# A change to a kernel

A Trainium2 kernel in raw Bass. Each change is traced through the code before it is run; then its result is given, and at the end why.

## The inputs

The reference program's inputs, by name, type and shape:

~~~text
x: float32 [6250, 256]
src: int32 [200000]
dst: int32 [200000]
L0_gnn_w1: float32 [256, 256]
L0_gnn_b1: float32 [256]
L0_gnn_g1: float32 [256]
L0_gnn_bt1: float32 [256]
L0_gnn_wg: float32 [512, 512]
L0_gnn_bg: float32 [512]
L0_gnn_gg: float32 [512]
L0_gnn_btg: float32 [512]
L0_gnn_w2: float32 [256, 512]
L0_gnn_b2: float32 [256]
L0_gnn_g2: float32 [256]
L0_gnn_bt2: float32 [256]
L0_ffn_Wr: float32 [256, 8]
L0_ffn_br: float32 [8]
L0_ffn_W1: float32 [8, 256, 256]
L0_ffn_b1: float32 [8, 256]
L0_ffn_g1: float32 [8, 256]
L0_ffn_be1: float32 [8, 256]
L0_ffn_m1: float32 [8, 256]
L0_ffn_v1: float32 [8, 256]
L0_ffn_W2: float32 [8, 256, 256]
L0_ffn_b2: float32 [8, 256]
L0_ffn_g2: float32 [8, 256]
L0_ffn_be2: float32 [8, 256]
L0_ffn_m2: float32 [8, 256]
L0_ffn_v2: float32 [8, 256]
L0_ffn_Wo: float32 [8, 256, 256]
L0_ffn_bo: float32 [8, 256]
~~~

## The kernel

This version passes the check below. Parts that the changes do not touch are left out, as marked.

~~~python
from contextlib import ExitStack
import numpy as np
import concourse.bass as bass
from concourse import mybir
F32 = mybir.dt.float32
F32R = mybir.dt.float32r
BF16 = mybir.dt.bfloat16
I32 = mybir.dt.int32
ALU = mybir.AluOpType
ACT = mybir.ActivationFunctionType
AXX = mybir.AxisListType.X
P = 128
N = 6250
C = 256
KC = C // P
E = 200000
NE = 8
NT = -(-N // P)
TPC = 7
NCH = NT // TPC
CW = TPC * P
NP = NT * P
TAIL = N - (NT - 1) * P
CUT = 512
PIECES = ((0, CUT), (CUT, CW - CUT))
LASTP = ((0, CUT), (CUT, CW - CUT - (NP - N)))
HW = CW // 2
NG = 7
GS = (8, 8, 6, 6, 6, 6, 6)
GO = tuple(sum(GS[:g]) for g in range(NG + 1))
STEPS = GO[NG]
ROUNDS = 34
WIN = ROUNDS * STEPS
NPE = 4
PSLOT = STEPS - NPE
PG = ROUNDS - 2
# ... lines 37 to 42 stand in the diff
IDB = 6
GM = 4
LASTW = E - (P - 1) * WIN
Q = WIN // 4
FIRSTG, BLOCKG = 3 * NG, 4
LOOKS = BLOCKG * NT
EARLY = 2 * NE + 5
NZ = 6
QUARTER = (0, 1, 3, 4)
PIECEW = 256
EPS = 1e-5
BN_EPS = 0.001
NEG = -1.0e37
# ... lines 56 to 60 left out
STEPN = NE * (NT // TPC)
assert NCH * TPC == NT and WIN * P >= E and (P - 1) * WIN < E and 4 * Q == WIN and PG * NPE == P and SLOTS * NG == NT
assert all(n % 2 == 0 for n in GS) and PSLOT % 2 == 0
assert BLOCKG == 4 and FIRSTG + LOOKS == NG * (PK - 1) and PK % 2 == 0 and PK >= 2 * NE
class Plan:
# ... lines 66 to 69 left out
    def region(self, *names_sizes):
        at, out = self.base, {}
        for name, size in names_sizes:
            out[name] = at
            at += -(-size // 64) * 64
            assert at <= self.top, (name, at, self.top)
        return out, at
    def at(self, name, shape, dtype, offset):
        return self.nc.alloc_sbuf_tensor_at(name, shape, dtype, offset=offset)
def build(nc, io):
    ctx = ExitStack()
    with ctx:
        plan = Plan(nc)
# ... lines 83 to 88 left out
        runs = nc.dram_tensor("runs", (N + P * WIN, C), F32, kind="Internal").ap()
        wsp = nc.dram_tensor("wsp", (NE, P, 2 * EW), F32, kind="Internal").ap()
        srcT_d = nc.dram_tensor("srcT_d", (PG, NPE * P), F32, kind="Internal").ap()
        MAT = KC * NP * 4
        small = [("ident", P * 4), ("vecs", 2048), ("stats", 4 * 2 * NCH * 6 * 4), ("fine", 2048),
                 ("pos", NT * 4)]
        common, free0 = plan.region(*small)
# ... lines 96 to 99 left out
        pos_i = plan.at("pos_i", [P, NT], I32, common["pos"])
        def sub(base, *names_sizes):
            at, out = base, {}
            for name, size in names_sizes:
                out[name] = at
                at += -(-size // 64) * 64
                assert at <= plan.top, (name, at, plan.top)
            return out
# ... lines 108 to 123 left out
        assert n <= 512
# ... lines 125 to 127 left out
        def bdv(name, j):
            a, k = der[name]
            return vecs[:, bass.ds(j + a, 1)]
        ps = ctx.enter_context(nc.psum_tensor("ps", [P, 8, 512], F32))
# ... lines 132 to 155 left out
        def windows(eng, tile, dram, s):
            full = dram[0:(P - 1) * WIN].rearrange("(p w) -> p w", w=WIN)
            eng.dma_start(tile[0:112, :], full[0:112, :]).then_inc(s, 16)
            eng.dma_start(tile[112:P - 1, :], full[112:P - 1, :]).then_inc(s, 16)
            eng.dma_start(tile[P - 1:P, 0:LASTW], dram[(P - 1) * WIN:E].rearrange("(a w) -> a w", a=1)).then_inc(s, 16)
        def tile_of(arr, c, t):
            return arr[:, bass.ds(c * TPC + t, 1), :].rearrange("p a n -> p (a n)")
        def layer_stats(dve, arr, c, s_done):
            for t in range(TPC):
                dve.bn_stats(st1[:, t, :], tile_of(arr, c, t))
            dve.drain()
            for t in range(TPC):
                dve.bn_aggr(mv1[:, t, :], st1[:, t, :])
            dve.drain()
            dve.sem_inc(s_done, 1)
        def layer_apply(act, out, arr, c):
# ... lines 172 to 178 stand in the diff
        zf = plan.at("zf", [P, NCH, 2, TPC, C], F32, places["gT"])
        ring = plan.at("ring", [P, STEPS, C], F32, places["zT"])
        src_i = plan.at("src_i", [P, WIN], I32, places["src"])
        pen = plan.at("pen", [P, WIN], F32, places["pen"])
        assert GM * CW == 2 * TPC * C and STEPS * C * 4 <= MAT == NT * C * 4
        def z_hi(c):
            return zhl[:, c, 0, :, :]
        def z_lo(c):
            return zhl[:, c, 1, :, :]
        def z_all(c):
            return zf[:, c, 1, :, :]
        def high_place(c):
            return places["gT"] + c * GM * CW * 4
        x_all = plan.at("x_all", [P, NT, C], F32, places["zT"])
        h0c = plan.at("h0c", [P, TPC, C], F32, high_place(0))
        h0h = [plan.at(f"h0h{j}", [P, KC, CW], F32R, high_place(2 + j)) for j in range(2)]
        h0l = [plan.at(f"h0l{j}", [P, KC, CW], F32R, high_place(4 + j)) for j in range(2)]
        def h0_of(c):
            return h0c[:] if c == 0 else x_all[:, c * TPC:(c + 1) * TPC, :]
        w1r = plan.at("w1r", [P, KC, C], F32, high_place(6))
# ... lines 199 to 205 stand in the diff
        junk = plan.at("junk", [P, Q], BF16, p2["junk"])
        dig = plan.at("dig", [P, WIN], I32, places["acc"])
        sel = plan.at("sel", [P, 2, P], BF16, p2["sel"])
        iof = plan.at("iof", [P, P], F32, p2["iof"])
        w_from = plan.at("w_from", [P, NT], F32, p2["from"])
        w_upto = plan.at("w_upto", [P, NT], F32, p2["upto"])
        next_i = plan.at("next_i", [P, 1], I32, p2["next"])
        iota = plan.at("iota_i", [P, P], I32, places["part_hi"])
# ... lines 214 to 221 stand in the diff
        dst_i = plan.at("dst_i", [P, WIN], I32, places["oh"])
        assert WIN * 4 <= SLOTS * NPE * P * 4 and WIN * 4 <= KC * NPE * P * 4 + PW * 4
        rowg = plan.at("rowg", [P, C], F32, high_place(6) + 3 * KC * C * 4)
        b1r = plan.at("b1r", [P, C], F32, places["oh"] + 6272)
        b1h = plan.at("b1h", [P, C], F32R, places["oh"] + 6272 + C * 4)
        bb = plan.at("bb", [P, C], F32R, places["oh"] + 6272 + 2 * C * 4)
        one2 = plan.at("one2", [P, P], F32R, places["oh"] + 6272 + 3 * C * 4)
        assert 6272 >= WIN * 4 and 6272 + 3 * C * 4 + P * 4 <= SLOTS * NPE * P * 4
        first_len = fine[:, 500:501]
        dst0 = fine[:, 501:502]
        dstz = fine[:, 502:503]
        dstn = fine[:, 503:504]
# ... lines 234 to 248 left out
        def bn_moments(dve, blocks, s_var):
# ... lines 250 to 252 left out
            dve.sem_inc(s_var, 1)
# ... lines 254 to 268 left out
        def rows(dram, c, last):
            return dram[bass.ds(c * CW, CW), :].rearrange("(t p) n -> p t n", p=P)
        with nc.Block() as block:
            @block.sync
            def _(sp):
                sp.dma_start(w1r[:], io["w1T"]).then_inc(s_w1, 16)
                sp.dma_start(rowg[:], io["rows"][0:1, :].rearrange("a n -> (a n)").partition_broadcast(P)).then_inc(s_rg, 16)
                sp.dma_start(x_all[:, 0:TPC, :], rows(io["x"], 0, False)).then_inc(s_x[0], 16)
                sp.dma_start(b1r[:], io["rows"][1:2, :].rearrange("a n -> (a n)").partition_broadcast(P)).then_inc(s_rb, 16)
                sp.dma_start(vecs[:, 0:nvec], io["vecs"]).then_inc(s_vec, 16)
                for c in range(1, NCH - 1):
                    sp.dma_start(x_all[:, c * TPC:(c + 1) * TPC, :], rows(io["x"], c, False)).then_inc(s_x[c], 16)
                a = (NCH - 1) * CW
                sp.wait_ge(s_zero, 1)
                sp.dma_start(x_all[:, NT - TPC:NT - 1, :],
                             io["x"][a:a + (TPC - 1) * P, :].rearrange("(t p) n -> p t n", p=P)).then_inc(s_x[NCH - 1], 16)
                sp.dma_start(x_all[0:TAIL, NT - 1, :], io["x"][N - TAIL:N, :]).then_inc(s_x[NCH - 1], 16)
# ... lines 286 to 299 left out
            def _(pool):
# ... lines 301 to 308 left out
                windows(pool, dst_i, io["dst"], s_dst)
                with nc.allow_non_contiguous_dma(reason="127 single elements, once"):
                    pool.dma_start(next_i[0:P - 1, :], bass.AP(io["dst"].tensor, WIN, [[WIN, P - 1], [1, 1]])).then_inc(s_dst, 16)
                windows(pool, src_i, io["src"], s_src)
                pool.memset(ones[:], 1.0).then_inc(s_idn, 1)
                pool.memset(zr[:], 0.0)
                pool.iota(iota[:], pattern=[[1, P]], base=0, channel_multiplier=0)
                pool.iota(node_i[:], pattern=[[P, NT]], base=0, channel_multiplier=1)
# ... lines 317 to 353 left out
            def _(dve):
                dve.memset(x_all[96:P, NT - 1, :], 0.0).then_inc(s_zero, 1)
# ... lines 356 to 361 left out
                def norm(c):
# ... lines 363 to 368 left out
                    dve.sem_inc(s_rs, 1)
# ... lines 370 to 372 left out
                def penalties():
                    dve.wait_ge(s_dst, 64)
                    dve.tensor_tensor(pen[:, 1:WIN], dst_i[:, 1:WIN], dst_i[:, 0:WIN - 1], ALU.not_equal)
                    dve.memset(pen[:, 0:1], 1.0)
                    dve.tensor_copy(dst0, dst_i[:, 0:1])
                    dve.drain()
                    dve.tensor_scalar(pen[:], pen[:], NEG, None, ALU.mult)
# ... lines 380 to 388 left out
                def table(t, mask):
                    dve.tensor_scalar(dig[:], dst_i[:], mask, None, ALU.bitwise_and)
                    dve.drain()
                    dve.tensor_copy(t[:, :, 0:Q], dig[:].rearrange("p (b n) -> p b n", n=Q))
# ... lines 393 to 401 left out
                dve.sem_inc(s_w1s, 1)
# ... lines 403 to 443 left out
            def _(pe):
# ... lines 445 to 453 left out
                def mm(c):
                    pe.wait_ge(s_lo, c + 1)
                    if c:
                        pe.wait_ge(s_z, c)
                    for t in range(TPC):
                        o, cols = banks(4, 4)[:, t * C:(t + 1) * C], slice(t * P, (t + 1) * P)
                        pe.matmul(o, one2[:], bb[:], start=True, stop=False)
                        r = three(pe, o, [((h0h[c % 2][:, k, cols], h0l[c % 2][:, k, cols]), (w1h[:, k, :], w1l[:, k, :])) for k in range(KC)],
                                  False, True)
                    r.then_inc(s_Z, 1)
                turn(0)
                turn(1)
                pe.wait_ge(s_wl, 1)
                pe.wait_ge(s_bb, 1)
                for c in range(NCH):
# ... lines 469 to 475 stand in the diff
        assert places["part_hi"] == places["part"] + PW * 4 and 2 * PW * 4 >= 3 * 512 * 4
        assert places["zT"] + STEPS * C * 4 + 512 * 4 + PIECEW * 4 <= places["gT"]
        wah = plan.at("wah", [P, KC, 512], F32R, places["part"])
        wa_at = (places["zT"] + STEPS * C * 4, places["part"] + KC * 512 * 4)
        war = [plan.at(f"war{k}", [P, 512], F32, at) for k, at in enumerate(wa_at)]
        wal = [plan.at(f"wal{k}", [P, 512], F32R, at) for k, at in enumerate(wa_at)]
        wbq = plan.at("wbq", [P, PIECEW], F32, places["zT"] + STEPS * C * 4 + 512 * 4)
        part_hi = plan.at("part_hi", [P, PW], F32R, places["part_hi"])
        srcTs = plan.at("srcTs", [P, P], F32, places["part"])
        ahead = plan.at("ahead", [P, P], F32, p2["ids"])
        wrap = plan.at("wrap", [P, P], F32, p2["ids"] + P * 4)
        accT = plan.at("accT", [P, KC, NPE * P], F32, places["acc"])
        zs_at = (places["oh"], p2["tab"], places["oh"] + 2 * KC * CUT * 4)
        assert zs_at[2] + 2 * KC * CUT * 4 <= places["part"] and zs_at[1] + 2 * KC * CUT * 4 <= p2["ids"]
        zs = [plan.at(f"zs{j}", [P, 2, KC, CUT], F32R, at) for j, at in enumerate(zs_at)]
        w = sub(places["oh"], ("tailT", KC * P * 4), ("scan", KC * P * 4), ("fix", C * 4), ("rowx", 3 * P * 4))
# ... lines 492 to 495 left out
        fixi = plan.at("fixi", [P, 1], I32, p2["fixi"])
        s_g = [sem(f"s_g{k}") for k in range(NG)]
        s_st = [sem(f"s_st{k}") for k in range(NG)]
        s_ids, s_ch, s_cp, s_from, s_sel, s_win, s_half, s_count, s_sums, s_prev, s_ends = (sem("s_" + k) for k in "ids ch cp from sel win half count sums prev ends".split())
        s_accS, s_back = sem("s_accS"), sem("s_back")
        s_ohd, s_oha, s_ohf, s_ab, s_pe, s_acc0, s_idp = sem("s_ohd"), sem("s_oha"), sem("s_ohf"), sem("s_ab"), sem("s_pe"), sem("s_acc0"), sem("s_idp")
        s_tt, s_tst, s_tev, s_zh, s_zl, s_srcf, s_srcT, s_srcS, s_srcD = sem("s_tt"), sem("s_tst"), sem("s_tev"), sem("s_zh"), sem("s_zl"), sem("s_srcf"), sem("s_srcT"), sem("s_srcS"), sem("s_srcD")
        s_row, s_c4, s_c5, s_c6, s_c7, s_p2d = (sem(f"s_c{k}_") for k in range(6))
        s_wa, s_wbq, s_wd, s_bgx, s_wah, s_wal, s_A, s_aev = (sem("s2_" + k) for k in "wa wbq wd bgx wah wal A aev".split())
        s_fsd = sem("s_fsd")
        s_part, s_xh, s_xl, s_xs = sem("s_part"), sem("s_xhi"), sem("s_xlo"), sem("s_xst")
        NPIECE = 2 * NCH
        ND, NA = NG * len(BD), NG * len(BA)
        def run_rows(step, n):
            return runs[N:, :].rearrange("(p w) n -> p (w n)", w=WIN)[:, bass.ds(step * C, n * C)]
        def rounds(body):
            for i in range(ROUNDS):
                body(i, i % 2, (i // 2, i % 2) if i < 2 * NE else None)
        def piece_of(n):
            a, w = PIECES[n % 2]
            return n // 2, a, w
        def turned(n, k):
# ... lines 518 to 523 stand in the diff
            return PSLOT // 2 * (i - 1) + p
        def gathered(i, g):
            return 16 * sum(by_pool(j, g) for j in range(i + 1))
        with nc.Block() as block:
            @block.gpsimd
            def _(pool):
                for i in range(ROUNDS):
                    for g in range(NG):
                        if i:
                            pool.wait_ge(s_st[g], 16 * i)
                        for k in range(GO[g], GO[g] + by_pool(i, g)):
                            if i and (k - GO[g]) % 4 == 0:
                                pool.wait_ge(s_ch, STEPS * i + k - LEAD)
                            pool.indirect_dma_start(ring[:, k, :], None, runs[0:N, :],
                                                    bass.IndirectOffsetOnAxis(ap=src_i[:, STEPS * i + k:STEPS * i + k + 1], axis=0)
                                                    ).then_inc(s_g[g], 16)
            @block.scalar
            def _(act):
                def picks_out(i):
                    two = (4, 2)[i % 2]
                    act.wait_ge(s_acc0, i + 1)
                    act.activation(accT[:].rearrange("p k n -> p (k n)"), banks(two, 2), ACT.Copy).then_inc(s_accS, 1)
                def result(i):
                    two = (4, 2)[(i - 1) % 2]
                    act.wait_ge(s_st[NG - 1], 16 * i)
                    act.wait_ge(s_ch, STEPS * i + 1)
                    act.wait_ge(s_back, i)
# ... lines 551 to 561 stand in the diff
                        return
                    J = pair(i, k // 2)
                    if k in GO:
                        act.wait_ge(s_g[GO.index(k)], gathered(i, GO.index(k)))
                    if J >= 2:
                        i0, p0 = divmod(J - 2, PSLOT // 2)
                        act.wait_ge(s_ch, STEPS * (i0 + 1) + 2 * p0 + 2)
                    act.activation(ps[:, RAWB[J % 2], :], ring[:, k:k + 2, :].rearrange("p s n -> p (s n)"), ACT.Copy).then_inc(s_cp, 1)
                def high(i):
                    wait(act, s_part, 16 * i + 16)
                    act.activation(part_hi[:], part[:], ACT.Copy).then_inc(s_xh, 1)
                def late_high():
                    act.wait_ge(s_wd, 4)
# ... lines 575 to 577 left out
                def hots(i, h, g):
                    raws = range(GO[g], GO[g + 1], 2)
                    (a, b), (c,) = BA
# ... lines 581 to 590 left out
                def numbers(i, h):
                    wait(act, s_ids, 16 * i + 16)
                    act.activation(ps[:, IDB, :], ids[:, bass.ds(h, 1), :].rearrange("p a n -> p (a n)"), ACT.Copy).then_inc(s_idp, 1)
                def body(i, h, piece):
# ... lines 595 to 603 left out
                    if i == EARLY + 5:
# ... lines 605 to 612 left out
                for c in range(NCH):
                    act.activation(z_hi(c), z_all(c), ACT.Copy).then_inc(s_zh, 1)
# ... lines 615 to 618 left out
                for i in range(PK):
# ... lines 620 to 626 left out
                def sums(n, m):
                    c, a, w = piece_of(n)
                    act.wait_ge(s_A, GM * n + m + 1)
                    act.activation(gT[:, c, m, a:a + w], ps[:, 4 + m, 0:w], ACT.Identity, bias=dv("bgx", m)).then_inc(s_aev, 1)
                picks_out(PK - 1)
                result(PK)
                act.wait_ge(s_count, NT)
# ... lines 634 to 643 left out
            def _(sp):
# ... lines 645 to 647 left out
                def columns(i, h):
                    sp.dma_start(ids[:, bass.ds(h, 1), :].rearrange("p a n -> p (a n)"),
                                 srcT_d[bass.ds(i, 1), :].rearrange("a n -> (a n)").partition_broadcast(P)).then_inc(s_ids, 16)
                def store(i, g):
                    wait(sp, s_ch, STEPS * i + GO[g + 1])
                    sp.dma_start(run_rows(STEPS * i + GO[g], GS[g]),
                                 ring[:, GO[g]:GO[g + 1], :].rearrange("p s n -> p (s n)")).then_inc(s_st[g], 16)
                def fetch(i, q, h):
                    if i:
                        wait(sp, s_xs, 32 * i)
                    sp.dma_start(part[:], io["Wx"][q, :, h * PW:(h + 1) * PW]).then_inc(s_part, 16)
                def keep(i, q, h):
                    wait(sp, s_xl, i + 1)
                    for a, t in ((0, part_hi[:].bitcast(F32)), (1, part[:])):
                        sp.dma_start(wsp[q, :, a * EW + h * PW:a * EW + (h + 1) * PW], t).then_inc(s_xs, 16)
                def subtrahend(j):
# ... lines 664 to 669 stand in the diff
                        wait(sp, s_ids, 16 * i + 16)
                        if not first:
                            wait(sp, s_oha, NA * i)
                        columns(i + 1, 1 - h)
                    if piece is not None:
                        fetch(i, *piece)
                    for g in range(NG):
                        store(i, g)
                        if g == 4 and piece is not None:
                            keep(i, *piece)
                        if g == 4 and i == EARLY:
                            sp.wait_ge(s_xs, 32 * 2 * NE)
                            for k in range(KC):
# ... lines 683 to 692 stand in the diff
            @block.vector
            def _(dve):
                def chain(i, k):
                    banked = by_bank(i, k)
                    row = ring[:, k, :]
                    if banked:
                        J = pair(i, k // 2)
                        row = ps[:, RAWB[J % 2], k % 2 * C:(k % 2 + 1) * C]
                        if k % 2 == 0:
                            dve.wait_ge(s_cp, J + 1)
                    elif k in GO:
                        dve.wait_ge(s_g[GO.index(k)], gathered(i, GO.index(k)))
                    if k == PSLOT and 1 <= i <= PK:
                        dve.wait_ge(s_pe, i)
                    if STEPS * i + k:
                        dve.wait_ge(s_ch, STEPS * i + k)
                    before = k - 1 if k else (0 if i == 0 else STEPS - 1)
                    dve.scalar_tensor_tensor(out=ring[:, k, :], in0=ring[:, before, :],
                                             scalar=pen[:, STEPS * i + k:STEPS * i + k + 1], in1=row,
# ... lines 712 to 718 stand in the diff
                def choose_upto(t):
                    dve.wait_ge(s_from, t + 1)
                    dve.scalar_tensor_tensor(out=sel[:, t % 2, :], in0=iof[:], scalar=w_upto[:, t:t + 1], in1=sel[:, t % 2, :],
                                             op0=ALU.is_lt, op1=ALU.mult).then_inc(s_sel, 1)
                def count(n):
                    t, b = divmod(n, BLOCKG)
                    dve.wait_ge(s_win, n + 1)
                    r = dve.tensor_scalar(junk[:], ps[:, 0, 0:Q], nodef[:, t:t + 1], None, ALU.is_le, ALU.add,
                                          accum_out=cnt[:, QUARTER[b], t:t + 1])
                    if b < BLOCKG - 1:
                        r.then_inc(s_half, 1)
                    else:
                        dve.tensor_copy(cnt[:, 2, t:t + 1], ps[:, 0, Q:Q + 1]).then_inc(s_count, 1)
                def late_bias():
                    dve.wait_ge(s_win, NG * (EARLY + 1) - FIRSTG)
                    dve.tensor_tensor(dv("bgx"), vec("bg"), ps[:, 0, 448:448 + GM], ALU.add).then_inc(s_bgx, 1)
                def late_weight(j):
                    dve.wait_ge(s_wbq, 16 * j + 16)
                    piece = war[j // 2][:, j % 2 * PIECEW:(j % 2 + 1) * PIECEW]
                    dve.tensor_tensor(piece, piece, wbq[:], ALU.subtract).then_inc(s_wd, 1)
# ... lines 739 to 748 left out
                def row_low(c):
                    dve.wait_ge(s_zh, c + 1)
                    dve.tensor_tensor(z_lo(c), z_all(c), z_hi(c).bitcast(F32), ALU.subtract).then_inc(s_zl, 1)
# ... lines 752 to 769 left out
                below, upper, window, before, has, node = (cnt[:, j, :] for j in range(6))
                def edge_sums():
# ... lines 772 to 776 left out
                    dve.tensor_scalar(window, window, float(WIN), None, ALU.mult)
                    dve.tensor_copy(node, nodef[:])
# ... lines 779 to 786 left out
                    dve.tensor_copy(before[:, 1:NT], window[:, 0:NT - 1]).then_inc(s_sums, 1)
                def ends():
                    dve.wait_ge(s_prev, 1)
                    dve.tensor_tensor(has, window, ps[:, 0, 0:NT], ALU.subtract).then_inc(s_ends, 1)
                    dve.scalar_tensor_tensor(out=below, in0=window, scalar=float(N - 1), in1=node, op0=ALU.add, op1=ALU.subtract)
# ... lines 792 to 794 left out
                    dve.tensor_tensor(below, below, node, ALU.add)
                    dve.drain()
                    dve.tensor_copy(pos_i[:], below)
                def first_ends():
                    dve.wait_ge(s_row, 32)
                    dve.tensor_copy(rowf[0:1, 0:P - 1], rowi[0:1, 0:P - 1])
                    dve.tensor_copy(rowf[0:1, P:2 * P - 1], rowi[0:1, P:2 * P - 1])
                    dve.memset(rowf[0:1, P - 1:P], 0.0)
                    dve.memset(rowf[0:1, 2 * P - 1:2 * P], 0.0)
                    dve.tensor_scalar(has[:, 0:1], node[:, 0:1], float(WIN), float(N - 1), ALU.mult, ALU.add)
# ... lines 805 to 809 left out
                    dve.sem_inc(s_c4, 1)
                def body(i, h, piece):
                    if i < PK:
                        wait(dve, s_idp, i + 1)
                    for g in range(NG):
# ... lines 815 to 819 left out
                        for j in range(3):
                            chain(i, k + j)
                            if i < PK:
                                one_hot(i, h, g, BD[j])
                        chain(i, k + 3)
                        if i == EARLY + 1 and g == 1:
# ... lines 826 to 828 left out
                        if at == 0 and 0 <= t < NT:
                            choose_from(t)
                        if i < PK:
                            one_hot(i, h, g, BD[3])
                        chain(i, k + 4)
                        if at == 0 and 0 <= t < NT:
                            choose_upto(t)
                        for k in range(GO[g] + 5, GO[g + 1]):
                            chain(i, k)
                        if i == 0 and g == 1:
                            expert_vectors()
                        if i == 0 and g == 0:
                            bn_affine(dve, KC, dv("tmp")[:, 0:2], vec("bt1"), dv("a1"), dv("c1"), s_bsd, 1)
                        if g == 3 and piece is not None:
                            low(i)
                        if i == PK - 1 and g == 1:
# ... lines 845 to 851 stand in the diff
                        if i == EARLY + 6 and g == 3:
                            late_low()
                dve.tensor_copy(srcf[:].rearrange("p (g s) -> p g s", s=NPE),
                                src_i[:, STEPS:STEPS * (PG + 1)].rearrange("p (g s) -> p g s", s=STEPS)[:, :, PSLOT:STEPS]).then_inc(s_srcf, 1)
                dve.tensor_copy(nodef[:], node_i[:])
                dve.tensor_copy(iof[:], iota[:])
                dve.tensor_scalar(nodeneg[:], node_i[:], -1.0, None, ALU.mult)
                dve.drain()
                dve.tensor_scalar(w_from[:], nodef[:], -1.0, nodef[:, 0:1], ALU.mult, ALU.add)
                dve.tensor_copy(tabl[:, :, Q:Q + 1], nodef[:, 0:1].unsqueeze(1).to_broadcast([P, 4, 1]))
                dve.memset(tabh[:, :, Q:Q + 1], 0.0)
                dve.drain()
                dve.tensor_scalar(w_upto[:], w_from[:], dstn, None, ALU.add)
# ... lines 865 to 867 left out
                dve.sem_inc(s_bnd, 1)
# ... lines 869 to 874 left out
            def _(pe):
                def look(q):
                    n = q - FIRSTG - 1
                    if 0 <= n < LOOKS:
# ... lines 879 to 884 left out
                        if q == NG * (EARLY + 1):
                            late_shift()
                        pe.matmul(ps[:, 0, 0:Q + 1], sel[:, t % 2, :], tabh[:, b, :], start=True, stop=False)
                        pe.matmul(ps[:, 0, 0:Q + 1], sel[:, t % 2, :], tabl[:, b, :], start=False, stop=True).then_inc(s_win, 1)
# ... lines 889 to 893 left out
                def edges_before():
                    pe.wait_ge(s_sums, 1)
                    pe.matmul(ps[:, 0, 0:NT], ahead[:], cnt[:, 2, :], start=True, stop=False)
                    pe.matmul(ps[:, 0, 0:NT], wrap[:], cnt[:, 3, :], start=False, stop=True).then_inc(s_prev, 1)
                def turn_back(i):
                    two = (4, 2)[i % 2]
                    pe.wait_ge(s_accS, i + 1)
                    for b in range(NPE):
                        for k in range(KC):
                            r = pe.transpose(ps[:, two + b // 2, b % 2 * C + k * P:b % 2 * C + (k + 1) * P],
                                             accT[:, k, b * P:(b + 1) * P], ident[:])
                    r.then_inc(s_back, 1)
                def picked(i):
                    two = (4, 2)[i % 2]
                    if i >= 2:
                        wait(pe, s_pe, i - 1)
                    for g in range(0, NG):
                        if i == 0:
                            wait(pe, s_zl, g + 1)
                        for v in range(SLOTS):
                            if v == 5:
                                look(NG * i + g)
                            if v in BD:
                                wait(pe, s_ohd, ND * i + len(BD) * g + BD.index(v) + 1)
                            else:
# ... lines 919 to 927 stand in the diff
                            turn_back(i - 1)
                        if i == PK - 1 and g == 4:
                            edges_before()
                    for k in range(KC):
                        r = pe.matmul(ps[:, two + k, 0:2], zr[:], zr[:, 0:2], start=False, stop=True, skip_group_check=True)
# ... lines 933 to 939 stand in the diff
                            u = 4 * c + 2 * m + j
                            if u >= NZ:
                                pe.wait_ge(s_tst, u - NZ + 1)
                            for t in range(w // P):
                                r = pe.transpose(ps[:, u % NZ, t * P:(t + 1) * P],
                                                 z_all(c)[:, a // P + t, m * P:(m + 1) * P], ident[:])
                            r.then_inc(s_tt, 1)
                for i in range(PK):
                    picked(i)
                turn_back(PK - 1)
                def columns(n, k):
                    c, a, w = piece_of(n)
                    if n == 1 and k == 0:
                        pe.wait_ge(s_pe, PK)
# ... lines 954 to 957 left out
                    for b, part_of in enumerate((z_hi(c), z_lo(c))):
# ... lines 959 to 962 left out
                def sums(n, m):
# ... lines 964 to 968 left out
                    cols = slice(m * P, (m + 1) * P)
                    three(pe, ps[:, 4 + m, 0:w],
                          [((wah[:, k, cols], wal[k][:, cols]), (zs[n % 3][:, 0, k, 0:w], zs[n % 3][:, 1, k, 0:w])) for k in range(KC)],
                          True, True).then_inc(s_A, 1)
                pe.wait_ge(s_ch, STEPS * (PK - 1))
# ... lines 974 to 986 left out
                pe.matmul(ps[:, 0, 256:256 + 2 * P], ones[0:1, :], rowf[0:1, :], start=True, stop=True)
        s_fg, s_fx = sem("s_fg"), sem("s_fx")
        with nc.Block() as block:
# ... lines 990 to 1015 left out
            def _(pe):
                for k in range(KC):
                    r = pe.transpose(ps[:, 4, k * P:(k + 1) * P], ring[:, STEPS - 1, k * P:(k + 1) * P], ident[:])
# ... lines 1019 to 1024 left out
            def _(pool):
                pool.indirect_dma_start(fix[:], None, runs, bass.IndirectOffsetOnAxis(ap=fixi[:], axis=0)).then_inc(s_fg, 16)
                pool.wait_ge(s_p2d, 1)
                pool.indirect_dma_start(runs, bass.IndirectOffsetOnAxis(ap=fixi[:], axis=0), fix[:], None).then_inc(s_fx, 16)
                pool.wait_ge(s_fx, 16)
        q = sub(places["ring"], ("w2h", 4 * C * 4), ("w2l", 4 * C * 4), ("wbh", KC * 512 * 4), ("wbl", KC * 512 * 4),
# ... lines 1031 to 1033 left out
        gm = plan.at("gm", [P, NT, C], F32, places["zT"])
# ... lines 1035 to 1043 left out
        with nc.Block() as block:
            @block.sync
            def _(sp):
                sp.dma_start(wbr[:], io["wgT"][:, KC:2 * KC, :]).then_inc(s_wb, 16)
                sp.dma_start(w2r[:], io["w2T"]).then_inc(s_w2, 16)
# ... lines 1049 to 1051 left out
            def _(pool):
                for c in range(NCH):
                    if c >= 2:
                        pool.wait_ge(s_T3, 2 * (c - 1))
                    for t in range(TPC):
                        if c:
                            pool.wait_ge(s_gm[t], 16 * c)
                        pool.indirect_dma_start(gm[:, c * TPC + t, :], None, runs,
                                                bass.IndirectOffsetOnAxis(ap=pos_i[:, c * TPC + t:c * TPC + t + 1], axis=0)).then_inc(s_gm[t], 16)
# ... lines 1061 to 1075 left out
            def _(dve):
                dve.sem_inc(s_gev, 2)
# ... lines 1078 to 1088 left out
                def g_out(c, m):
                    dve.wait_ge(s_G, 2 * (GM * c + m) + 2)
                    gs = gT[:, c, m, :]
                    dve.tensor_tensor(gs, banks(4 + 2 * (m % 2), 2)[:, 0:CW], gs, ALU.add).then_inc(s_gev, 1)
                def stats(c, m):
                    for b, (a, w) in enumerate(PIECES):
                        dve.bn_stats(bnst[:, m, 2 * c + b, :], gT[:, c, m, a:a + w])
                def finish(c, m):
                    for b, (a, w) in enumerate(PIECES):
                        dve.wait_ge(s_G, 2 * (GM * c + m) + b + 1)
                        gs = gT[:, c, m, a:a + w]
# ... lines 1100 to 1103 left out
                        dve.bn_stats(bnst[:, m, 2 * c + b, :], gT[:, c, m, a:a + LASTP[b][1]])
# ... lines 1105 to 1126 left out
                dve.sem_inc(s_bnv, 1)
                bn_affine(dve, GM, vec("gg"), vec("btg"), dv("ag"), dv("cg"), s_bsd, 2)
            @block.tensor
            def _(pe):
# ... lines 1131 to 1137 left out
                def sums(c, m):
                    pe.wait_ge(s_gev, GM * c + m + 1)
                    cols = slice(m * P, (m + 1) * P)
                    for b, (a, w) in enumerate(PIECES):
                        if m == 0:
                            pe.wait_ge(s_ml, 2 * c + b + 1)
                        three(pe, ps[:, 4 + 2 * (m % 2) + b, 0:w],
                              [((wbh[:, k, cols], wbl[:, k, cols]), (mh[:, c % 2, k, a:a + w], ml[:, c % 2, k, a:a + w])) for k in range(KC)],
# ... lines 1146 to 1155 left out
        q = sub(free0, ("oT", MAT), ("gT", 2 * MAT), ("w2h", 4 * C * 4), ("w2l", 4 * C * 4),
                ("u", 2 * 4 * HW * 4), ("uh", 2 * 4 * HW * 4), ("ul", 2 * 4 * HW * 4))
        assert q["gT"] == places["gT"]
        oT = plan.at("oT", [P, KC, NP], F32, q["oT"])
        assert q["w2h"] == places["ring"]
# ... lines 1161 to 1166 left out
        fw = plan.at("fw", [P, 3, 2, 3, KC, C], F32R, free0 + MAT)
        y = plan.at("y", [P, 3, TPC, C], F32, free0 + MAT + 3 * 2 * EW * 4)
# ... lines 1169 to 1174 left out
        assert MAT % 64 == 0 and 3 * 2 * EW * 4 % 64 == 0 and 3 * 2 * EW * 4 + TPC * C * 4 <= 4 * GM * CW * 4
        with nc.Block() as block:
# ... lines 1177 to 1186 left out
            def _(act):
                def gelu(n, k):
                    c, j = n // 2, n % 2
                    return act.activation(u[:, j, k, :], gT[:, c, k, j * HW:(j + 1) * HW], ACT.Gelu_apprx_tanh,
# ... lines 1191 to 1209 left out
            def _(dve):
                dve.sem_inc(s_ul, 2)
                dve.sem_inc(s_oev, 2)
# ... lines 1213 to 1239 left out
                dve.sem_inc(s_ul, 1)
# ... lines 1241 to 1246 left out
                dve.sem_inc(s_bnv, 1)
                bn_affine(dve, KC, vec("g2"), vec("bt2"), dv("a2"), dv("c2"), s_bsd, 3)
            @block.tensor
            def _(pe):
                pe.sem_inc(s_O, 2)
                for k in range(GM):
                    pe.wait_ge(s_ulk, k + 1)
                    for m in range(KC):
                        cols = slice(m * P, (m + 1) * P)
                        r = three(pe, ps[:, m, 0:HW], [((w2h[:, k, cols], w2l[:, k, cols]), (uh[:, 0, k, :], ul[:, 0, k, :]))],
                                  k == 0, k == GM - 1)
                r.then_inc(s_O, 1)
                for n in range(1, NH):
# ... lines 1260 to 1262 left out
                    for m in range(KC):
                        cols = slice(m * P, (m + 1) * P)
                        r = three(pe, ps[:, 2 * j + m, 0:HW],
                                  [((w2h[:, k, cols], w2l[:, k, cols]), (uh[:, j, k, :], ul[:, j, k, :])) for k in range(GM)], True, True)
# ... lines 1267 to 1271 left out
        q = sub(free0, ("oT", MAT), ("fw", 3 * 2 * EW * 4), ("y", 3 * TPC * C * 4), ("v", KC * CW * 4), ("hn", TPC * C * 4),
# ... lines 1273 to 1275 left out
        assert q["fw"] == free0 + MAT and q["y"] == q["fw"] + 3 * 2 * EW * 4
# ... lines 1277 to 1293 left out
        s_wr, s_z, s_v, s_V, s_x1, s_mv2, s_sd2, s_hn, s_N, s_nh, s_nl, s_L, s_lg, s_LT, s_lc, s_sub, s_exp, s_w = (
            sem("s5_" + k) for k in "wr z v V x1 mv2 sd2 hn N nh nl L lg LT lc sub exp w".split())
# ... lines 1296 to 1309 left out
        with nc.Block() as block:
            @block.sync
            def _(sp):
                sp.dma_start(wr[:], io["Wr"]).then_inc(s_wr, 16)
                sp.wait_ge(s_z, 1)
                sp.dma_start(br[0:NE, :], io["br"]).then_inc(s_wr, 16)
                sp.dma_start(bo[:].rearrange("p e n -> p (e n)"), io["bo"].rearrange("e n -> (e n)").partition_broadcast(P)).then_inc(s_bo, 16)
                residual(sp, 1)
                residual(sp, 2)
                for n in range(STEPN):
                    c, e = divmod(n, NE)
                    if c < LAST and e == NE - 1:
                        sp.wait_ge(s_acc, TPC * (n + 1))
                        sp.dma_start(rows(io["out"], c, False), y[:, c % 3, :, :]).then_inc(s_out[c % 3], 16)
# ... lines 1324 to 1331 left out
                sp.dma_start(io["out"][a:a + 4 * P, :].rearrange("(t p) n -> p t n", p=P), y[:, LAST % 3, 0:4, :]).then_inc(s_outx, 16)
                sp.wait_ge(s_acc, TPC * STEPN)
                sp.dma_start(io["out"][a + 4 * P:a + (TPC - 1) * P, :].rearrange("(t p) n -> p t n", p=P),
                             y[:, LAST % 3, 4:TPC - 1, :]).then_inc(s_outx, 16)
                sp.dma_start(io["out"][N - TAIL:N, :], y[0:TAIL, LAST % 3, TPC - 1, :]).then_inc(s_outx, 16)
# ... lines 1337 to 1340 left out
            def _(pool):
                pool.memset(br[:], 0.0).then_inc(s_z, 1)
                for c in range(1, NCH):
                    pool.wait_ge(s_res[c % 3], 16 * (c // 3 + 1))
                    if c < NCH - 1:
                        pool.dma_start(y[:, c % 3, :, :], rows(io["x"], c, False), accum_op=ALU.add).then_inc(s_rx[c % 3], 16)
                    else:
                        a = c * CW
                        pool.dma_start(y[:, c % 3, 0:TPC - 1, :], io["x"][a:a + (TPC - 1) * P, :].rearrange("(t p) n -> p t n", p=P),
                                       accum_op=ALU.add).then_inc(s_rx[c % 3], 16)
                        pool.dma_start(y[0:TAIL, c % 3, TPC - 1, :], io["x"][N - TAIL:N, :], accum_op=ALU.add).then_inc(s_rx[c % 3], 16)
# ... lines 1352 to 1427 left out
            def _(dve):
# ... lines 1429 to 1445 left out
                def first_aggr(h):
# ... lines 1447 to 1449 left out
                    dve.sem_inc(s_mv2, 1)
# ... lines 1451 to 1460 left out
                def first_lo(h):
                    t0, t1 = BHALF[h]
                    at = slice(t0 * P, t1 * P)
# ... lines 1464 to 1466 left out
                def measure(c):
# ... lines 1468 to 1474 left out
                    dve.sem_inc(s_mv2, 1)
# ... lines 1476 to 1482 left out
                def norm_lo(c, h):
                    t0, t1 = BHALF[h]
                    at = slice(t0 * P, t1 * P)
# ... lines 1486 to 1583 left out
            def _(pe):
# ... lines 1585 to 1621 left out
                def first_L1():
                    pe.wait_ge(s_fw[0], 16)
                    for b, (a, w) in enumerate(PIECES):
                        pe.wait_ge(s_nl, b + 1)
                        for m in range(KC):
                            cols = slice(m * P, (m + 1) * P)
                            r = three(pe, ps[:, 2 * m + b, 0:w],
                                      [((fw[:, 0, 0, 0, k, cols], fw[:, 0, 1, 0, k, cols]), (hnh[:, 0, k, a:a + w], hnl[:, 0, k, a:a + w]))
# ... lines 1630 to 1632 left out
                def logits(c):
# ... lines 1634 to 1636 left out
                    for b, (a, w) in enumerate(PIECES):
                        at = slice(a, a + w)
# ... lines 1639 to 1647 left out
                def layer(n, j, m, src_h, src_l):
                    cols = slice(m * P, (m + 1) * P)
                    for b, (a, w) in enumerate(PIECES):
                        r = three(pe, ps[:, 2 * m + b, 0:w],
                                  [((fw[:, n % 3, 0, j, k, cols], fw[:, n % 3, 1, j, k, cols]), (src_h[:, k, a:a + w], src_l[:, k, a:a + w]))
# ... lines 1653 to 1666 left out
                def L3(n):
                    pe.wait_ge(s_hl6, 4 * n + 4)
                    b = n % 3
                    for i, (t0, t1) in enumerate(PAIRS):
# ... lines 1671 to 1674 left out
                        for t in range(t0, t1):
                            st = slice(t * P, (t + 1) * P)
# ... lines 1677 to 1709 left out
def kernel(**inputs):
    from concourse import bacc
    from concourse.bass_utils import run_bass_kernel_spmd as run
    a = {k: np.ascontiguousarray(v) for k, v in inputs.items()}
    def cols(v):
        return np.ascontiguousarray(np.reshape(v, (-1, P)).T)
    def blocks(w):
        return np.ascontiguousarray(w.reshape(w.shape[0] // P, P, w.shape[1]).transpose(1, 0, 2))
    g, f = "L0_gnn_", "L0_ffn_"
    named = {"b1": a[g + "b1"], "g1": a[g + "g1"], "bt1": a[g + "bt1"], "bg": a[g + "bg"], "gg": a[g + "gg"], "btg": a[g + "btg"],
             "b2": a[g + "b2"], "g2": a[g + "g2"], "bt2": a[g + "bt2"],
             "fb1": a[f + "b1"], "fg1": a[f + "g1"], "fbe1": a[f + "be1"], "fm1": a[f + "m1"], "v1": a[f + "v1"],
             "fb2": a[f + "b2"], "fg2": a[f + "g2"], "fbe2": a[f + "be2"], "fm2": a[f + "m2"], "v2": a[f + "v2"]}
    data = {
        "x": a["x"], "src": a["src"], "dst": a["dst"],
        "vecs": np.concatenate([cols(named[n]) for n, _ in VECS], axis=1),
        "rows": np.stack([named["g1"].reshape(-1), named["b1"].reshape(-1)]),
        "w1T": blocks(a[g + "w1"].T), "wgT": blocks(a[g + "wg"].T), "w2T": blocks(a[g + "w2"].T),
# ... lines 1728 to 1734 stand in the diff
    r = run(nc, [{"in_" + k: v for k, v in data.items()}], core_ids=[0])
    return r.results[0]["out"]
~~~

## The check

Each version is built for the chip and then run in the instruction-level simulator with its race detector on. The run must end, and the outputs must be finite and agree with the reference within bounds. A version can fail by a data race, a semaphore race, a deadlock, NaN or inf, wrong values, a read of memory that it has not written, or a refusal by the build. The simulator fills memory that was never written with NaN and refuses most reads of bytes that still belong to an earlier tile.

## Change 1, to the kernel above

~~~diff
--- before.py
+++ after.py
@@ -37,6 +37,8 @@
 PK = PG
 SLOTS = 7
 LEAD = 21
+HOTS = 2 * SLOTS
+DESCS = 4096
 BD = (1, 3, 4, 6)
 BA = ((0, 2), (5,))
 RAWB = (1, 7)
@@ -172,7 +174,7 @@
             for t in range(TPC):
                 r = act.activation(out[:, t, :], tile_of(arr, c, t), ACT.Identity, bias=nm1[:, t:t + 1], scale=rs1[:, t:t + 1])
             return r
-        places = sub(free0, ("zT", MAT), ("gT", 2 * MAT), ("ring", 0), ("src", WIN * 4), ("pen", WIN * 4), ("oh", SLOTS * NPE * P * 4),
+        places = sub(free0, ("zT", MAT), ("gT", 2 * MAT), ("ring", 0), ("src", WIN * 4), ("pen", WIN * 4), ("oh", HOTS * NPE * P * 4),
                      ("acc", KC * NPE * P * 4), ("part", PW * 4), ("part_hi", PW * 4), ("free", 0))
         gT = plan.at("gT", [P, NCH, GM, CW], F32, places["gT"])
         zhl = plan.at("zhl", [P, NCH, 2, TPC, C], F32R, places["gT"])
@@ -199,7 +201,7 @@
         w1h = plan.at("w1h", [P, KC, C], F32R, high_place(6) + KC * C * 4)
         w1l = plan.at("w1l", [P, KC, C], F32R, high_place(6) + 2 * KC * C * 4)
         p2 = sub(places["free"], ("tab", 4 * (Q + 1) * 4), ("junk", 2 * Q * 2), ("sel", P * 4), ("ids", 2 * NPE * P * 4),
-                 ("cnt", 6 * NT * 4), ("zr", P * 2), ("rowi", 2 * P * 4), ("rowf", 2 * P * 4), ("node", NT * 4), ("nodef", NT * 4),
+                 ("cnt", 6 * NT * 4), ("zr", P * 2), ("node", NT * 4), ("nodef", NT * 4),
                  ("nodeneg", NT * 4), ("from", NT * 4), ("upto", NT * 4), ("next", 64), ("fixi", 64), ("iof", P * 4), ("ones", P * 4))
         tabh = plan.at("tabh", [P, 4, Q + 1], BF16, p2["tab"])
         tabl = plan.at("tabl", [P, 4, Q + 1], BF16, p2["tab"] + 8 * (Q + 1))
@@ -214,8 +216,9 @@
         ones = plan.at("ones", [P, P], F32, p2["ones"])
         cnt = plan.at("cnt", [P, 6, NT], F32, p2["cnt"])
         zr = plan.at("zr", [P, P], BF16, p2["zr"])
-        rowi = plan.at("rowi", [1, 2 * P], I32, p2["rowi"])
-        rowf = plan.at("rowf", [1, 2 * P], F32, p2["rowf"])
+        rowi = plan.at("rowi", [1, 2 * P], I32, places["zT"] + STEPS * C * 4 + 512 * 4)
+        rowf = plan.at("rowf", [1, 2 * P], F32, places["oh"] + 4 * KC * CUT * 4)
+        assert 2 * P <= PIECEW and 4 * KC * CUT * 4 + 2 * P * 4 <= HOTS * NPE * P * 4
         node_i = plan.at("node_i", [P, NT], I32, p2["node"])
         nodef = plan.at("nodef", [P, NT], F32, p2["nodef"])
         nodeneg = plan.at("nodeneg", [P, NT], F32, p2["nodeneg"])
@@ -469,7 +472,7 @@
                     mm(c)
                     if c + 2 < NCH:
                         turn(c + 2)
-        oh = plan.at("oh", [P, SLOTS, NPE * P], F32R, places["oh"])
+        oh = plan.at("oh", [P, HOTS, NPE * P], F32R, places["oh"])
         ids = plan.at("ids", [P, 2, NPE * P], F32, p2["ids"])
         srcf = plan.at("srcf", [P, PG * NPE], F32, places["part_hi"] + P * 4)
         part = plan.at("part", [P, PW], F32, places["part"])
@@ -518,6 +521,8 @@
             return (4, 6)[k] if n == 0 else (2, 0)[k]
         def by_pool(i, g):
             return GS[g] - (NPE if g == NG - 1 and 1 <= i <= PK else 0)
+        def hot(i, g, v):
+            return SLOTS * ((i + g) % 2) + v
         def by_bank(i, k):
             return 1 <= i < PK - 1 and k < PSLOT
         def pair(i, p):
@@ -551,11 +556,11 @@
                     act.activation(ring[:, PSLOT:STEPS, :].rearrange("p s n -> p (s n)"), banks(two, 2), ACT.Copy).then_inc(s_pe, 1)
                 def distance(i, h, g, v):
                     wait(act, s_ohf, NT * i + SLOTS * g + v + 1)
-                    return act.activation(oh[:, v, :], ids[:, bass.ds(h, 1), :].rearrange("p a n -> p (a n)"), ACT.Abs,
+                    return act.activation(oh[:, hot(i, g, v), :], ids[:, bass.ds(h, 1), :].rearrange("p a n -> p (a n)"), ACT.Abs,
                                           bias=nodeneg[:, bass.ds(SLOTS * g + v, 1)])
                 def one_hots(i, g, j):
                     wait(act, s_ab, NA * i + len(BA) * g + j + 1)
-                    slots = slice(BA[j][0], BA[j][-1] + 1, max(1, BA[j][-1] - BA[j][0]))
+                    slots = slice(hot(i, g, BA[j][0]), hot(i, g, BA[j][-1]) + 1, max(1, BA[j][-1] - BA[j][0]))
                     act.activation(oh[:, slots, :], oh[:, slots, :].bitcast(F32), ACT.Relu, bias=ones[:, 0:1], scale=-1.0).then_inc(s_oha, 1)
                 def raw(i, k):
                     if not by_bank(i, k) or k >= GO[NG]:
@@ -664,6 +669,11 @@
                     if j:
                         sp.wait_ge(s_wd, j)
                     sp.dma_start(wbq[:], io["wgT"][:, KC + j // 2, j % 2 * PIECEW:(j % 2 + 1) * PIECEW]).then_inc(s_wbq, 16)
+                def borders():
+                    sp.wait_ge(s_wd, 4)
+                    with nc.allow_non_contiguous_dma(reason="127 single elements, once"):
+                        sp.dma_start(rowi[0:1, 0:P - 1], bass.AP(io["dst"].tensor, WIN - 1, [[0, 1], [WIN, P - 1]])).then_inc(s_row, 16)
+                        sp.dma_start(rowi[0:1, P:2 * P - 1], bass.AP(io["dst"].tensor, WIN, [[0, 1], [WIN, P - 1]])).then_inc(s_row, 16)
                 def body(i, h, piece):
                     first = isinstance(i, int) and i == 0
                     if i < PK - 1:
@@ -683,10 +693,9 @@
                                 sp.dma_start(war[k][:], io["wgT"][:, k, :]).then_inc(s_wa, 16)
                         if g == 4 and EARLY <= i < EARLY + 4:
                             subtrahend(i - EARLY)
+                        if g == 4 and i == EARLY + 8:
+                            borders()
                 columns(0, 0)
-                with nc.allow_non_contiguous_dma(reason="127 single elements, once"):
-                    sp.dma_start(rowi[0:1, 0:P - 1], bass.AP(io["dst"].tensor, WIN - 1, [[0, 1], [WIN, P - 1]])).then_inc(s_row, 16)
-                    sp.dma_start(rowi[0:1, P:2 * P - 1], bass.AP(io["dst"].tensor, WIN, [[0, 1], [WIN, P - 1]])).then_inc(s_row, 16)
                 rounds(body)
                 for g in range(NG):
                     sp.wait_ge(s_st[g], 16 * ROUNDS)
@@ -712,7 +721,7 @@
                                              op0=ALU.add, op1=ALU.max).then_inc(s_ch, 1)
                 def one_hot(i, h, g, v):
                     wait(dve, s_ohf, NT * i + SLOTS * g + v + 1)
-                    dve.tensor_scalar(oh[:, v, :], ps[:, IDB, :],
+                    dve.tensor_scalar(oh[:, hot(i, g, v), :], ps[:, IDB, :],
                                       nodef[:, SLOTS * g + v:SLOTS * g + v + 1], None, ALU.is_equal).then_inc(s_ohd, 1)
                 def choose_from(t):
                     dve.tensor_scalar(sel[:, t % 2, :], iof[:], w_from[:, t:t + 1], None, ALU.is_ge).then_inc(s_from, 1)
@@ -845,7 +854,7 @@
                             edge_sums()
                         if i == PK and g == 1:
                             ends()
-                        if i == PK and g == 4:
+                        if i == PK + 1 and g == 0:
                             first_ends()
                         if EARLY + 1 <= i <= EARLY + 4 and g == 3:
                             late_weight(i - EARLY - 1)
@@ -919,9 +928,9 @@
                                 wait(pe, s_oha, NA * i + len(BA) * g + (1 if v in BA[0] else 2))
                             for k in range(KC):
                                 cols = slice(k * P, (k + 1) * P)
-                                pe.matmul(ps[:, two + k, :], z_hi(g)[:, v, cols], oh[:, v, :], start=g == 0 and v == 0, stop=False,
+                                pe.matmul(ps[:, two + k, :], z_hi(g)[:, v, cols], oh[:, hot(i, g, v), :], start=g == 0 and v == 0, stop=False,
                                           skip_group_check=True)
-                                r = pe.matmul(ps[:, two + k, :], z_lo(g)[:, v, cols], oh[:, v, :], start=False,
+                                r = pe.matmul(ps[:, two + k, :], z_lo(g)[:, v, cols], oh[:, hot(i, g, v), :], start=False,
                                               stop=False, skip_group_check=True)
                             r.then_inc(s_ohf, 1)
                         if g == 1 and i:
@@ -933,7 +942,7 @@
                     r.then_inc(s_acc0, 1)
                 pe.wait_ge(s_srcf, 1)
                 pe.transpose(ps[:, 6, 0:P], srcf[:], ident[:]).then_inc(s_srcT, 1)
-                pe.sem_inc(s_ohf, SLOTS)
+                pe.sem_inc(s_ohf, HOTS)
                 for c in range(NCH):
                     for m in range(KC):
                         for j, (a, w) in enumerate(PIECES):
@@ -1728,7 +1737,7 @@
         "Wr": blocks(a[f + "Wr"]), "br": a[f + "br"].reshape(NE, 1), "bo": a[f + "bo"],
         "Wx": np.stack([np.concatenate([blocks(a[f + k][e]).reshape(P, KC * C) for k in ("W1", "W2", "Wo")], axis=1) for e in range(NE)]),
     }
-    nc = bacc.Bacc("TRN2", target_bir_lowering=False, num_devices=1)
+    nc = bacc.Bacc("TRN2", target_bir_lowering=False, num_devices=1, dynamic_dma_scratch_size=DESCS)
     io = {k: nc.dram_tensor("in_" + k, v.shape, I32 if v.dtype.kind == "i" else F32, kind="ExternalInput").ap() for k, v in data.items()}
     io["out"] = nc.dram_tensor("out", (N, C), F32, kind="ExternalOutput").ap()
     build(nc, io)
~~~

### Trace

1. Hunks in order.
- Constants: `HOTS = 14`, `DESCS = 4096`.
- `places`: `oh` grows from 14336 to 28672 bytes; `acc`, `part`, `part_hi`, `free` and `p2` move up 14336.
- `p2` loses `rowi` and `rowf`, 1024 bytes each.
- `rowi` moves onto `wbq`'s address; `rowf` moves to `places["oh"] + 16384`; a new assert.
- `oh` becomes `[P, 14, 512]`; `hot(i, g, v)` picks a half.
- `distance`, `one_hots` (ACT), `one_hot` (DVE) and the `picked` matmuls (PE) index `oh` by `hot`.
- The two `rowi` DMAs (`s_row`) move into `borders()`, behind `s_wd >= 4`, in round `EARLY + 8`.
- `first_ends()` moves to round `PK + 1`, group 0.
- The `s_ohf` start credit goes from 7 to 14.
- The descriptor scratch is set to 4096.

2. Numbers. NT = 49, STEPS = 46, WIN = 1564, Q = 391, PG = PK = 32, EARLY = 21, MAT = 2·6272·4 = 50176. The new assert: 256 ≤ 256 and 16384 + 1024 ≤ 28672; both hold.

3. Does the parity of `hot` follow the running group count? Let G = 7i + g. Since 7 is odd, G mod 2 = (i + g) mod 2. Group (0,0) uses slots 0–6, (0,6) uses 0–6, (1,0) uses 7–13, (31,6) uses 7–13. Consecutive groups alternate across the round boundary too.

4. Does a writer overwrite a slot the PE still reads? The writer waits `s_ohf >= NT*i + SLOTS*g + v + 1` = 7G + v + 1. With credit 14, this needs 7(G − 2) + v + 1 PE increments, which is the `r.then_inc(s_ohf, 1)` of group G − 2, slot v.
- G = 0 and 1 wait for at most 14: the credit alone.
- G = 2, v = 0 waits for 15: the PE's first slot, slot 0, the same one.
- G = 223, v = 6 waits for 1568 = 14 + 1554, group 221's last increment, slot 13.
The increment sits on the last matmul, and the Trainium skill's page "TensorE: Matmul & The Clock Gate" states that matmuls start and end in program order. The write lands only on a freed slot.

5. Reader side. The PE still waits `s_ohd` and `s_oha` by running counts, which do not depend on the slot. `one_hots` for `BA[0]` gives `slice(7, 10, 2)` = slots 7 and 9 on odd groups, and `slice(12, 13, 1)` for `BA[1]`; `distance` writes the same `hot` slots. The loosened waits are all lower than before in PE progress, so they add no cycle.

6. Did the old `s_ohf` wait also guard `ids` and bank `IDB`? Both are refilled per round.
- `columns(i + 1, 1 - h)` waits `s_oha >= NA * i`, all ACT one-hots of round i − 1, the last of which follows ACT's reads of that half.
- The readers of `ps[:, IDB, :]` wait `s_idp >= i + 1`.
- The wait that holds `numbers(i + 1)` behind DVE's last read of bank 6 lies in lines 595–603, left out. If it counts on PE progress, `s_ohd` still implies the read; the printed lines show no reliance on the credit of 7.

7. Second half of `oh`, first write. G = 1 writes bytes oh+14336 onward on the credit. In the new layout nothing of this block lies there except `zs[2]` and `rowf`, which are used late. `dst_i`, `b1r`, `bb`, `one2` sit below oh+9856 and belong to the first block. `dig` follows `places["acc"]` and no longer neighbours them differently.

8. `rowi` on `wbq`. `wbq` is at zT + 47104 + 2048, 1024 bytes; `rowi` is 256·4 = 1024 bytes on partition 0. `subtrahend(j)` fills `wbq` in rounds 21–24. `late_weight(j)` reads it in rounds 22–25 and increments `s_wd` on completion. `borders()` in round 29 begins `sp.wait_ge(s_wd, 4)`, the fourth read, which itself waited `s_wbq >= 64`. Write after read and write after write are both closed by that line. The DVE passed round 25 before SP's `store(29, 4)` could pass, so the wait cannot hang.

9. First read of `rowi`. `first_ends` waits `s_row >= 32`, both DMAs, and reads `0:127` and `128:255`, exactly what they write. Elements 127 and 255 are never read. No wait was attached to the removed DMAs, so none goes with them.

10. `rowf` at oh+16384..17408 is slot 8 on partition 0, that is `hot` for v = 1 on odd groups. Its last PE read is group (31,6). `first_ends` now follows `chain(33, ·)`, and so `chain(32, 42)`, which has `dve.wait_ge(s_pe, 32)`. That increment comes from `result(32)` after `s_back >= 32`, from `turn_back(31)` after all of `picked(31)`. This chain of semaphores orders the `rowf` write after the last read, which the old place at (32,4) would not have given. All 256 elements are written: two copies and two memsets.

11. `rowf` against `zs`. Each `zs` tile is 2·2·512·4 = 8192 bytes: `zs[0]` at oh+0, `zs[2]` at oh+8192..16384. `rowf` begins where `zs[2]` ends. The tiles of `w` end at 1024 + 1024 + 1024 + 1536 = 4608. No overlap. `zs_at[1] + 8192 <= p2["ids"]`: 6272 + 1600 + 512 = 8384 is unchanged.

12. Can the later `first_ends` deadlock? It raises `s_c4`; the likely consumer is the PE's last matmul on `rowf` into bank 0, and its wait is in lines 974–986, left out. DVE needs for round 33, group 0 the gathers, which wait on `s_st` and `s_ch` of round 32, and `s_pe >= 32`; none of these printed waits depends on `s_c4`. `has[:, 0:1]` is written a full round further from `ends()`.

13. Space. From `free0`: 3·50176 = 150528; `src`, `pen` 12544; `oh` 28672; `acc` 4096; `part`, `part_hi` 2·PW·4 with PW ≥ 768 by assert, 6144 if PW = 768. `p2`: 6272 + 1600 + 512 + 4096 + 1216 + 256 + 5·256 + 64 + 64 + 512 + 512 = 16384. Common, by the printed sizes: 512 + 2048 + 1344 + 2048 + 256 = 6208. Total 224576. Active SBUF is 229376 by the Trainium skill's page "SBUF — State Buffer"; less 4096 leaves about 225,100, a margin of about 550. Growth is 14336 − 2048 = 12288, exactly 16384 − 4096, so the margin equals the old one provided `plan.base` and `plan.top` follow the scratch; lines 66–69 are left out.

14. Smaller scratch. The Trainium skill's page "Debugging Trainium Hangs" names too many descriptors for the carveout on the Pool queue as a hang cause. 4096 bytes on 16 partitions would hold 4096 descriptors of 16 bytes. The Pool DMAs are 128-row gathers, a 128-row scatter, a 127-element load, windows of up to 112 rows, and accumulating loads of up to 896 rows of 1 KiB. None reaches that count alone; how the ring throttles many in flight, the Trainium skill does not say.

15. Weighing. No printed line gives a certain fault. Possible ones, by order met: a build refusal over space or scratch size (steps 13, 14), then a descriptor limit at run time, then a race on bank `IDB` (step 6). The riskiest new access is the `rowf` write into slot 8, closed by `dve.wait_ge(s_pe, i)` at `k == PSLOT`, i = 32. The forecast is a pass.

Verdict before the run: it passes the check (chance of passing: 72 in 100).

### Result

The version passed the check. It also gave the right result on a Trainium2 chip.

## Why change 1 passed

A near version read memory that it had not written, or went out of bounds:

~~~text
RuntimeError: Attempt to read data for sbuf tensor zs1_1069 (id: 66) accessed memory that's potentially conflicting with
  - rowf_83 (line 80, 
~~~

From that version to this one:

~~~diff
--- before.py
+++ after.py
@@ -218,6 +218,6 @@
         zr = plan.at("zr", [P, P], BF16, p2["zr"])
         rowi = plan.at("rowi", [1, 2 * P], I32, places["zT"] + STEPS * C * 4 + 512 * 4)
-        rowf = plan.at("rowf", [1, 2 * P], F32, p2["junk"])
-        assert 2 * P <= PIECEW and 2 * P * 4 <= 2 * Q * 2
+        rowf = plan.at("rowf", [1, 2 * P], F32, places["oh"] + 4 * KC * CUT * 4)
+        assert 2 * P <= PIECEW and 4 * KC * CUT * 4 + 2 * P * 4 <= HOTS * NPE * P * 4
         node_i = plan.at("node_i", [P, NT], I32, p2["node"])
         nodef = plan.at("nodef", [P, NT], F32, p2["nodef"])
@@ -855,5 +855,5 @@
                         if i == PK and g == 1:
                             ends()
-                        if i == PK and g == 4:
+                        if i == PK + 1 and g == 0:
                             first_ends()
                         if EARLY + 1 <= i <= EARLY + 4 and g == 3:
~~~

The easiest place to break was the new home of `rowf`, since dropping it from `p2` forces it onto bytes that another tile uses.

The near version put it at `p2["junk"]`. `tab` takes 4·392·4 = 6272 bytes, so `junk` begins at tab+6272. `zs[1]` stands at `p2["tab"]` and is 2·2·512·4 = 8192 bytes long, so it covers tab+6272..7296, all 1024 bytes of `rowf`. The message names that pair: a read of `zs1_1069` conflicting with `rowf_83`. The rule is the simulator's: most reads are refused when the bytes belong to another tile. The `rowf` write likely fell between the fill of `zs[1]` and its read; the fill is left out.

This version uses `places["oh"] + 4 * KC * CUT * 4`, oh+16384, exactly where `zs[2]` (oh+8192..16384) ends, so no `zs` tile is touched. Those bytes are slot 8 of `oh`, last read by the matmuls of round 31, group 6. Moving `first_ends()` to `i == PK + 1 and g == 0` places it after `chain(32, 42)`, whose `dve.wait_ge(s_pe, i)` follows `result(32)`, `s_back` and `turn_back(PK - 1)`. The new address with the old call site was not run.

In the kernel before the change `rowf` had its own entry in `p2`, beyond `ids`, which the assert `zs_at[1] + 2 * KC * CUT * 4 <= p2["ids"]` keeps clear of `zs[1]`.

The trace in hindsight. Steps 10 and 11 decided it: the wait on `s_pe` orders the `rowf` write after slot 8's last read, and oh+16384 clears `zs[2]`.

One remark is false: step 12 says `has[:, 0:1]` is written a full round further from `ends()`, but `first_ends()` moves from round 32, group 4 to round 33, group 0, three groups later and six groups after `ends()`. The verdict did not rest on it. 

Steps 6, 12 and 13 rested on left-out lines; step 13 also guessed PW = 768, and its sum of 224576 recounts. Step 10's remark on the old call site was not run. Step 14 guessed at the descriptor ring.

The pass settles the build's space, the guard on bank `IDB` and the later `s_c4`; the right result on the chip shows the 4096 scratch sufficed in that run.

To carry over. When a small buffer gives up its own region and is laid over another tile's address, compute its byte range against every tile that spans those bytes, including larger ones that start in an earlier region, and find the wait, drain or barrier that puts its first write after their last access, read or write, or its last access before their first write.
